# A change to a kernel

A Trainium2 kernel in raw Bass. Each change is traced through the code before it is run; then its result is given, and at the end why.

## The inputs

From the reference program:

~~~python
kernel_name = 'mk_adaln_d1_jaxref_r8_02c83b'
~~~

The reference program's inputs, by name, type and shape:

~~~text
L0_attn_x: float32 [2, 512, 512]
L0_attn_wq: float32 [512, 4096]
L0_attn_wk: float32 [512, 1024]
L0_attn_wv: float32 [512, 1024]
L0_attn_wo: float32 [4096, 512]
L0_ffn_w12: float32 [1024, 512]
L0_ffn_b12: float32 [1024]
L0_ffn_w3: float32 [512, 512]
L0_ffn_b3: float32 [512]
L0_c: float32 [2, 512]
L0_wmod: float32 [512, 3072]
~~~

## The kernel

This version passes the check below. Parts that the changes do not touch are left out, as marked.

~~~python
import concourse.bass as bass
from concourse import mybir
from contextlib import ExitStack
import numpy as np
B, T, HID = 2, 512, 512
H, KV, HD = 32, 8, 128
FF = 512
P = 128
TT = T // P
KC = HID // P
REP = H // KV
EPS = 1e-5
SCALE = 1.0 / float(np.sqrt(HD))
MASKED = -1.0e30
HIGHEST = 3.0e38
SLOTS = B * TT
ORDER = [0, 3, 1, 2]
QT = 4
W32 = P // QT
HALF = HD // 2
PLACES = [2, 4]
CHUNKS = {0: [(0, 1)], 1: [(0, 2)], 2: [(0, 2), (2, 3)], 3: [(0, 2), (2, 4)]}
CHUNKS_BEFORE = [sum(len(CHUNKS[ORDER[r]]) for r in range(s)) for s in range(TT + 1)]
CHUNKS_UNIT = CHUNKS_BEFORE[TT]
ROPE_FIRST = 6
ROPE_GROUP = 10
UNITS = [(u // B, u % B) for u in range(B * (KV - 2))] + [(KV - 2, 0), (KV - 1, 0), (KV - 1, 1), (KV - 2, 1)]
LOAD = [sum(UNITS[v][0] != UNITS[v - 1][0] for v in range(1, u + 1)) for u in range(len(UNITS))]
F_ROWS = 3 * KC
F_SLOTS = [TT * (u + 2) - 2 for u in range(F_ROWS)]
MOVES = 16 * QT
def adaln_block(nc, x, wq, wk, wv, wo, w12, b12, w3, b3, c, wmod, cos_t, sin_t, mask_t, ident_t, out):
    f32, f32r, i32 = mybir.dt.float32, mybir.dt.float32r, mybir.dt.int32
    ALU, ACT = mybir.AluOpType, mybir.ActivationFunctionType
    x_tiles = x.rearrange("b (i p) f -> p (b i) f", p=P)
    out_tiles = out.rearrange("b (i p) f -> p (b i) f", p=P)
    wq_v = wq.rearrange("(k p) n -> p k n", p=P)
    wk_v = wk.rearrange("(k p) n -> p k n", p=P)
    wv_v = wv.rearrange("(k p) n -> p k n", p=P)
    wo_v = wo.rearrange("(h p) n -> p h n", p=P)
    wmod_v = wmod.rearrange("(p k) n -> p k n", p=P)
    w12_v = w12.rearrange("(m p) k -> p m k", p=P)
    w3_v = w3.rearrange("(n p) m -> p n m", p=P)
    spread = nc.dram_tensor("spread_dram", (2, QT, W32, REP, T), f32).ap()
    v_dram = nc.dram_tensor("v_dram", (P, QT, P), f32).ap()
    f_dram = nc.dram_tensor("f_dram", (2, F_ROWS, HID, P), f32).ap()
    gates_dram = nc.dram_tensor("gates_dram", (2, B, HID), f32).ap()
    st = ExitStack()
    with st:
        def sb(name, shape, dt=f32):
            return st.enter_context(nc.sbuf_tensor(name, shape, dt))
        def over(name, shape, dt=f32):
            with nc.sbuf_tensor(name, shape, dt) as t:
                return t
        def sem(name):
            return st.enter_context(nc.semaphore(name))
        cos_sb = sb("cos_sb", [P, T])
        sin_sb = sb("sin_sb", [P, T])
        mask_sb = sb("mask_sb", [P, T])
        ident = sb("ident", [P, P])
        acc = sb("acc", [P, B * TT, HID])
        hT = [sb(f"hT_{s}", [P, KC, B * T], f32r) for s in ("hi", "lo")]
        x4_e1 = over("x4_e1", [P, KC, HID])
        wq_hi_sb = sb("wq_hi_sb", [P, KC, REP * HD], f32r)
        wq_raw = over("wq_raw", [P, KC, REP * HD])
        wq_s = [wq_hi_sb, sb("wq_lo_sb", [P, KC, REP * HD], f32r)]
        x_ring = over("x_ring", [P, TT, HID])
        wk_hi_sb = sb("wk_hi_sb", [P, KC, HD], f32r)
        wk_raw = over("wk_raw", [P, KC, HD])
        wk_s = [wk_hi_sb, sb("wk_lo_sb", [P, KC, HD], f32r)]
        wv_hi_sb = sb("wv_hi_sb", [P, KC, HD], f32r)
        wv_raw = over("wv_raw", [P, KC, HD])
        wv_s = [wv_hi_sb, sb("wv_lo_sb", [P, KC, HD], f32r)]
        wmod_sb = over("wmod_sb", [P, 6, KC, HID])
        wo_hi_sb = sb("wo_hi_sb", [P, REP, HID], f32r)
        wo_raw = over("wo_raw", [P, REP, HID])
        wo_s = [wo_hi_sb, sb("wo_lo_sb", [P, REP, HID], f32r)]
        y_tmp = over("y_tmp", [P, TT, HID])
        attn = [sb(f"attn_{s}", [P, 2, REP * P], f32r) for s in ("hi", "lo")]
        pT, pT_raw = [[None, None], [None, None]], [None, None]
        for par in range(2):
            shape = [P, REP, PLACES[par], P]
            pT[0][par] = sb(f"pT_hi{par}", shape, f32r)
            pT_raw[par] = over(f"pT_raw{par}", shape)
            pT[1][par] = sb(f"pT_lo{par}", shape, f32r)
        wmod_blocks = [wmod_sb[:, (3, 5, 4, 0, 1, 2)[m], :, :] for m in range(6)]
        gate_k = over("gate_k", [P, B, HID])
        kT = [[None, None], [None, None]]
        k_both = [sb(f"k_both{b}", [P, 2, T], f32r) for b in range(B)]
        for b in range(B):
            for s in range(2):
                kT[s][b] = k_both[b][:, s, :]
        v_s = [sb(f"v_{s}", [P, B, TT, HD], f32r) for s in ("hi", "lo")]
        qT = [[None, None], [None, None]]
        x4_e0, x4_y0 = None, None
        for half in range(2):
            for s in range(2):
                if half == 0:
                    home = over(f"x4_{('e0', 'y0')[s]}", [P, KC, HID])
                    x4_e0, x4_y0 = (home, None) if s == 0 else (x4_e0, home)
                qT[s][half] = sb(f"qT_{s}{half}", [P, T // W32, REP, W32], f32r)
        probs = [sb(f"probs{par}", [P, PLACES[par], QT, QT, W32]) for par in range(2)]
        turned = sb("turned", [P, QT, TT, P])
        rope_tmp = sb("rope_tmp", [P, 2, 2, T])
        f_raw = over("f_raw", [P, HID])
        f_hi_sb = sb("f_hi_sb", [P, HID], f32r)
        gate_a0 = over("gate_a0", [P, HID])
        f_blocks = over("f_blocks", [P, HID])
        f_lo_sb = sb("f_lo_sb", [P, HID], f32r)
        cT = sb("cT", [P, B, KC])
        c_exp = sb("c_exp", [P, B, KC])
        c_silu = sb("c_silu", [P, B, KC])
        mod = sb("mod", [P, 6 * KC, B])
        one_plus = sb("one_plus", [P, 2 * KC, B])
        b12T = sb("b12T", [P, 2 * FF // P])
        neg_b1 = sb("neg_b1", [P, FF // P])
        stats = sb("stats", [P, B * TT, 6])
        moments = sb("moments", [P, B * TT, 2])
        rstd = sb("rstd", [P, B * TT, 1])
        var_eps = sb("var_eps", [P, B * TT, 1])
        newton = sb("newton", [P, B * TT, 1])
        shift = sb("shift", [P, B * TT, 1])
        neg_max = sb("neg_max", [P, 2, QT])
        row_sum = sb("row_sum", [P, 2, QT])
        row_inv = sb("row_inv", [P, 2, QT])
        def bank(name):
            return st.enter_context(nc.psum_tensor(name, [P, 512], f32))
        s_banks = [bank(f"s_bank{i}") for i in range(QT)]
        q_bank, x_bank, o_bank, out_bank = bank("q_bank"), bank("x_bank"), bank("o_bank"), bank("out_bank")
        ident_in, tables_in, c_in, b_in = sem("ident_in"), sem("tables_in"), sem("c_in"), sem("b_in")
        mask_in, h_hi_act = sem("mask_in"), sem("h_hi_act")
        x_in, wmod_in = [sem(f"x_in{i}") for i in range(3)], [sem(f"wmod_in{m}") for m in range(6)]
        wmod_half_in = [sem(f"wmod_half_in{m}") for m in range(2)]
        wq_in = [sem(f"wq_in{h}") for h in range(REP)]
        wk_in, wv_in, wo_in = sem("wk_in"), sem("wv_in"), sem("wo_in")
# ... lines 136 to 184 left out
        MODS, TURNED = [0, 1, 3, 4, 5, 2], [0, 1, 3, 4]
# ... lines 186 to 193 left out
        POOL_SUMS = (1, 2)
        PARTS = [(0, 0), (0, 1), (1, 0)]
        def need(eng, s, per, g, off):
            if isinstance(g, int):
                if per * g + off > 0:
                    eng.wait_ge(s, per * g + off)
            elif per + off > 0:
                eng.wait_ge(s, g * per + off)
            else:
                assert per * (KV - 2) + off <= 0
        def tile_of(s):
            return ORDER[s % TT]
        def width(s, t):
            return W32 * (QT * tile_of(s) + t + 1)
        def rope_q_at(s):
            return s + (s > 0) + (s > TT)
        def rope_k_at(s):
            return rope_q_at(s) + 1
        def chunks_to(s):
            return CHUNKS_UNIT * (s // TT) + CHUNKS_BEFORE[s % TT]
        def query_of(s):
            u = (s + 5) // 4
            return u // 2, u % 2, u % 2, (s + 5) % 4
        def rope_rows(n, dims):
            rows = rope_tmp[:, n % 2, 0, :]
            return rows if dims == 2 else rows.rearrange("p (t w) -> p t w", w=W32)
        def row_tile(n):
            return TT * (n // TT) + ORDER[n % TT]
        def x_row(n):
            return f_raw[:, :] if n < 2 else x_ring[:, (n + 2) % TT, :]
        def w12_block(s, k, u):
            return w12T[s][:, (KC * u + k) * P:(KC * u + k + 1) * P]
        def w3_columns(s, m):
            return w3T[s].rearrange("p n (m c) -> p n m c", c=P)[:, :, m, :]
        def fresh(v):
            return 0 < v < len(UNITS) and LOAD[v] != LOAD[v - 1]
        def makes_v(g, s):
            return s == TT - 1 if g == KV - 1 else s % TT == 2
        def batch_of(v):
            return UNITS[v][1]
        def f_row_at(g, s):
            m = SLOTS * g + s
            return F_SLOTS.index(m) if m in F_SLOTS else None
        def slot_rows(par, t, n):
            return probs[par][:, :, :, t, :].rearrange("p a c s -> p (a c) s")[:, n[0]:n[1], :]
        def prob_rows(s, t):
            i, par = tile_of(s), s % 2
            first = QT * (PLACES[par] - 1 - i)
            return slot_rows(par, t, (first, first + QT * i + t + 1))
        block = st.enter_context(nc.Block())
        @block.sync
        def _(sp):
            def load_wmod(m, part=slice(0, KC), done=None):
                sp.dma_start(wmod_blocks[m][:, part, :],
                             wmod_v[:, part, m * HID:(m + 1) * HID]).then_inc(done or wmod_in[m], 16)
            def load_wmod_halves(m):
                load_wmod(m, slice(0, KC // 2), wmod_half_in[m])
                load_wmod(m, slice(KC // 2, KC))
            def load_wq(g, h):
                at = g * (REP * HD) + h * HD
                sp.dma_start(wq_raw[:, :, h * HD:(h + 1) * HD], wq_v[:, :, at:at + HD]).then_inc(wq_in[h], 16)
            def load_wk(g):
                sp.dma_start(wk_raw[:, :, :], wk_v[:, :, g * HD:(g + 1) * HD]).then_inc(wk_in, 16)
            def load_wv(g):
                sp.dma_start(wv_raw[:, :, :], wv_v[:, :, g * HD:(g + 1) * HD]).then_inc(wv_in, 16)
            def load_wo(g):
                sp.dma_start(wo_raw[:, :, :], wo_v[:, g * REP:(g + 1) * REP, :]).then_inc(wo_in, 16)
            def blocks_to_dram(g, s):
                par, i = s % 2, tile_of(s)
                need(sp, blocks_turned, SLOTS, g, s + 1)
                need(sp, pT_in[par], 16 * TT, g, 16 * (s // 2))
                for h in range(REP):
                    sp.dma_start(spread[par, :, :, h, 0:(i + 1) * P].rearrange("c s n -> s c n"),
                                 turned[W32 * h:W32 * (h + 1), :, TT - 1 - i:, :].rearrange("p c a t -> p c (a t)")
                                 ).then_inc(blocks_out, 16)
            def blocks_to_keys(g, s):
                par, i = s % 2, tile_of(s)
                need(sp, blocks_out, MOVES * SLOTS, g, MOVES * (s + 1))
                need(sp, attn_done, SLOTS, g, s - 1)
                sp.dma_start(pT_raw[par][:, :, PLACES[par] - 1 - i:, :].rearrange("p h a t -> p h (a t)"),
                             spread[par, :, :, :, 0:(i + 1) * P].rearrange("c s h n -> (c s) h n")).then_inc(pT_in[par], 16)
            load_wmod_halves(0)
            for i in range(2):
                sp.dma_start(acc[:, 2 * i:2 * i + 2, :], x_tiles[:, 2 * i:2 * i + 2, :]).then_inc(x_in[i], 16)
            load_wmod_halves(1)
            load_wk(0)
            for h in range(2):
                load_wq(0, h)
            sp.dma_start(acc[:, TT:2 * TT, :], x_tiles[:, TT:2 * TT, :]).then_inc(x_in[2], 16)
            for h in range(2, REP):
                load_wq(0, h)
            for dst, src in ((cos_sb, cos_t), (sin_sb, sin_t)):
                sp.dma_start(dst[:, :], src).then_inc(tables_in, 16)
            load_wv(0)
            load_wmod(3)
            sp.dma_start(mask_sb[:, :], mask_t).then_inc(mask_in, 16)
            for m in (4, 5, 2):
                load_wmod(m)
            sp.dma_start(b12T[:, :], b12.rearrange("(m p) -> p m", p=P), allow_slow_non_contiguous=True).then_inc(b_in, 16)
            def load_f_rows(u):
                if u > 0:
                    sp.wait_ge(f_out, MOVES * 2 * u)
                else:
                    sp.wait_ge(gates_out, 16 * 2)
                src = w12_v[:, u, :] if u < 2 * KC else w3_v[:, u - 2 * KC, :]
                sp.dma_start(f_raw[:, :], src).then_inc(f_in, 16)
            def store_v(g, off):
                need(sp, v_turned, 2, g, off)
                need(sp, v_in, 2 * 16, g, 16 * (off - 1))
                for a in range(QT):
                    sp.dma_start(v_dram[:, a, :].rearrange("(c y) n -> y c n", y=W32),
                                 turned[W32 * a:W32 * (a + 1), :, 0, :]).then_inc(v_out, 16)
            def load_v(g, off):
                need(sp, v_out, 2 * MOVES, g, MOVES * off)
                sp.dma_start(turned[:, :, 0, :], v_dram).then_inc(v_in, 16)
            def store_f_rows(u):
                sp.wait_ge(f_lo, u + 1)
                for part, src in enumerate((f_hi_sb, f_lo_sb)):
                    for a in range(QT):
                        rows = slice(W32 * a, W32 * (a + 1))
                        sp.dma_start(f_dram[part, u, :, rows].rearrange("(c r) m -> r c m", r=W32),
                                     src[rows, :].rearrange("r (c m) -> r c m", m=W32).bitcast(f32)).then_inc(f_out, 16)
            def load_w12(m):
                for u in (m, KC + m):
                    for part in range(2):
                        sp.dma_start(w12T[part][:, KC * P * u:KC * P * (u + 1)].rearrange("p (k m) -> p k m", k=KC).bitcast(f32),
                                     f_dram[part, u, :, :].rearrange("(k p) m -> p k m", p=P)).then_inc(w12_in[m], 16)
            def load_gate(a, b):
                sp.dma_start(gate_w[a][b], gates_dram[a, b:b + 1, :].to_broadcast([P, HID])).then_inc(gate_in[a + b * (1 - a) * 2], 16)
            def load_row(n):
                sp.dma_start(x_row(n), x_tiles[:, row_tile(n), :]).then_inc(xr_in[n % TT], 16)
            def group(g, first=False, last=False):
                for s in range(SLOTS):
                    m, r = SLOTS * g + s, s % TT
                    v = m // TT + 2
                    if f_row_at(g, s + 1) is not None:
                        load_f_rows(f_row_at(g, s + 1))
                    if fresh(v):
                        sp.wait_ge(q_proj, REP * (v - 1) + r + 1)
                        load_wq(UNITS[v][0], r)
                        if r == 1:
                            sp.wait_ge(k_proj, v)
                            load_wk(UNITS[v][0])
                        if r == 3:
                            sp.wait_ge(v_proj, v)
                            load_wv(UNITS[v][0])
                    if r == 3 and fresh(m // TT):
                        sp.wait_ge(wo_made, m - 3)
                        load_wo(UNITS[m // TT][0])
                    if g == KV - 2 and s == 6:
                        sp.wait_ge(gates_out, 16 * 2)
                        sp.wait_ge(f_out, MOVES * 2 * F_ROWS)
                        load_gate(0, 0)
                        load_row(0)
                    if s == 0 and last:
                        sp.wait_ge(x_joined, 1)
                        load_row(1)
                    if s == 1 and last:
                        sp.wait_ge(k_proj, B * KV)
                        load_row(2)
                        load_row(3)
                    if s == 3 and last:
                        sp.wait_ge(roped, ROPE_GROUP * KV)
                        load_gate(0, 1)
                    if s == 5 and last:
                        sp.wait_ge(scores_ready, QT * (SLOTS * KV - TT))
                        for b in range(B):
                            load_gate(1, b)
                    if f_row_at(g, s - 2) is not None:
                        store_f_rows(f_row_at(g, s - 2))
                    if not (first and s == 0):
                        blocks_to_keys(g, s - 1)
                    if s == 1 and first:
                        sp.wait_ge(mod_rows, 4)
                        load_wo(0)
                    if s > 0 and makes_v(g, s - 1):
                        load_v(g, 2 + (s - 1) // TT)
                    if s == 4 and last:
                        sp.wait_ge(v_proj, B * KV)
                        load_row(TT)
                        load_row(TT + 1)
                    if s in (4, 5) and last:
                        load_w12(s - TT)
                    if s == 5 and last:
                        load_w12(2)
                    if s == 4 and last:
                        sp.wait_ge(x_joined, TT)
                        load_row(TT + 2)
                        load_row(TT + 3)
                        sp.dma_start(b3_w, b3.rearrange("(a n) -> a n", a=1).to_broadcast([P, HID])).then_inc(b3_in, 16)
                    blocks_to_dram(g, s)
                    if makes_v(g, s):
                        store_v(g, 2 + s // TT)
                    if first and s in (3, 4):
                        a = 4 - s
                        sp.wait_ge(gates_made, s - 2)
                        sp.dma_start(gates_dram[a, :, :], mod_row[(2, 5)[a]]).then_inc(gates_out, 16)
            store_v(0, 1)
            load_v(0, 1)
            group(0, first=True)
            for g in range(1, KV - 1):
                group(g)
            group(KV - 1, last=True)
            blocks_to_keys(KV - 1, SLOTS - 1)
            load_w12(3)
            sp.wait_ge(scores_ready, QT * SLOTS * KV)
            for part in range(2):
                for n in range(KC):
                    sp.dma_start(w3T[part][:, n, :].rearrange("p (m c) -> p m c", m=KC).bitcast(f32),
                                 f_dram[part, 2 * KC + n, :, :].rearrange("(m p) c -> p m c", p=P)).then_inc(w3_in, 16)
            for w in range(B * TT):
                if w < TT or w - TT in POOL_SUMS:
                    sp.wait_ge(y_made_pool, w + 1 if w < TT else TT + POOL_SUMS.index(w - TT) + 1)
                else:
                    sp.wait_ge(y_made, w - TT + 1 - sum(TT + i < w for i in POOL_SUMS))
                sp.dma_start(out_tiles[:, w, :], acc[:, w, :]).then_inc(y_stored, 16)
            sp.wait_ge(y_stored, 16 * B * TT)
        @block.tensor
        def _(pe):
            def product(dst, lhs, rhs, chunks, ready=None):
                todo = [(cc, a, b) for cc in chunks for a, b in PARTS]
                for k, (cc, a, b) in enumerate(todo):
                    if ready is not None and k % len(PARTS) == 0:
                        pe.wait_ge(ready, cc + 1)
                    last = pe.matmul(dst, lhs(a, cc), rhs(b, cc), start=(k == 0), stop=(k == len(todo) - 1))
                return last
            def project_k(b, ready=None):
                product(x_bank[:, :], lambda a, k: wk_s[a][:, k, :],
                        lambda a, k: hT[a][:, k, b * T:(b + 1) * T], range(KC), ready).then_inc(k_proj, 1)
            def first_k():
                for k in range(KC + 1):
                    if k < KC:
                        pe.wait_ge(*((h_hi[0], k + 1) if k < 2 else (h_hi_act, k - 1)))
                        for a in range(2):
                            pe.matmul(x_bank[:, :], wk_s[a][:, k, :], hT[0][:, k, 0:T], start=(k == 0 and a == 0), stop=False)
                    if k >= 1:
                        pe.wait_ge(h_lo[0], k)
                        last = pe.matmul(x_bank[:, :], wk_s[0][:, k - 1, :], hT[1][:, k - 1, 0:T], start=False, stop=(k == KC))
                last.then_inc(k_proj, 1)
            def project_v(b):
                product(x_bank[:, :], lambda a, k: wv_s[a][:, k, :],
                        lambda a, k: hT[a][:, k, b * T:(b + 1) * T], range(KC)).then_inc(v_proj, 1)
            def project_q(dst, b, h, ready=None):
                product(dst, lambda a, k: wq_s[a][:, k, h * HD:(h + 1) * HD],
                        lambda a, k: hT[a][:, k, b * T:(b + 1) * T], range(KC), ready).then_inc(q_proj, 1)
            def slot_query(g, s):
                v, h = (SLOTS * g + s + 5) // TT, (s + 5) % TT
                if not (isinstance(g, int) and g == 0 and s == 0):
                    need(pe, roped, ROPE_GROUP, g, ROPE_FIRST + rope_q_at(s) - (1 if s % TT == 1 else 0))
                pe.wait_ge(wq_lo, REP * LOAD[v] + h + 1)
                project_q(q_bank[:, :], batch_of(v), h)
            def scores(g, s):
                b, i = s // TT, tile_of(s)
                if s % TT == 0:
                    need(pe, rope_lo, ROPE_GROUP, g, (ROPE_FIRST - 1) if s == 0 else ROPE_FIRST + rope_q_at(2) + 1)
                for t in range(QT):
                    need(pe, rows_maxed, QT * SLOTS, g, QT * (s - 1) + t + 1)
                    n = width(s, t)
                    if i == 0:
                        pe.matmul(s_banks[t][:, 0:2 * P].rearrange("p (a n) -> p a n", a=2)[:, :, 0:n], qT[0][b][:, t, :, :],
                                  k_both[b][:, :, 0:n], start=True, stop=False)
                        pe.matmul(s_banks[t][:, 0:n], qT[1][b][:, t, :, :], kT[0][b][:, 0:n],
                                  start=False, stop=True).then_inc(scores_ready, 1)
                    else:
                        product(s_banks[t][:, 0:n], lambda a, _: qT[a][b][:, QT * i + t, :, :],
                                lambda a, _: kT[a][b][:, 0:n], [0]).then_inc(scores_ready, 1)
            def attend(g, s):
                b, i, par = s % SLOTS // TT, tile_of(s), s % 2
                need(pe, attn_lo, SLOTS, g, s)
                if s % TT == 0:
                    need(pe, v_lo, 2, g, (s + SLOTS) // TT - 1)
                for n, (lo, hi) in enumerate(CHUNKS[i]):
                    done = chunks_to(s + SLOTS) - 2 * CHUNKS_UNIT + n + 1
                    for bb, ready in enumerate((pT_hi, pT_lo)):
                        need(pe, ready, 2 * CHUNKS_UNIT, g, done)
# ... lines 469 to 472 left out
                last.then_inc(attn_done, 1)
            def project_out(g, s, dst=None, added=None):
                need(pe, attn_lo, SLOTS, g, s + 1)
                dst = dst or out_bank
                if isinstance(g, int) and g == 0 and s == 0:
                    pe.wait_ge(gates_made, 2)
                need(pe, wo_added, SLOTS, g, s if added is None else added)
                todo = [(h, a, bb) for h in range(REP) for a, bb in PARTS]
                if s % TT == 0:
# ... lines 482 to 492 left out
            def group(g, first=False, last=False):
                for s in range(TT if last else SLOTS):
# ... lines 495 to 501 left out
                    if first and s == 2:
                        modulation_rows(2)
                    if not (last and s == 3):
                        slot_query(g, s)
                    if first and s == 1:
                        pe.wait_ge(roped, ROPE_FIRST + rope_k_at(0) + 1)
                        modulation_rows(5)
                    if s == 3 and not first and not last:
                        project_out(g, s - 4)
                    v = (SLOTS * g + s) // TT + 1
# ... lines 512 to 523 left out
                    if first and s == 3:
                        pe.wait_ge(mod_read, 1)
                    if not (first and s < 3):
                        attend(g, s - 3)
                    if s != 3 and not (first and s < 4):
                        project_out(g, s - 4)
            def last_unit():
# ... lines 531 to 558 left out
            def turn_x(b, chunks):
                for k in chunks:
                    if b == 1:
                        pe.wait_ge(h_ready[0], k + 1)
                    if b == 1 and k == KC - 1:
                        pe.wait_ge(mod_rows_copied, 3)
                    for i in range(TT):
                        last = pe.transpose(s_banks[k][:, i * P:(i + 1) * P],
                                            acc[:, TT * b + i, k * P:(k + 1) * P], ident[:, :])
                    last.then_inc(x_turned, 1)
            def warm(count):
                for _ in range(count):
                    pe.matmul(x_bank[:, :], zeros[:, 0:P], zeros, start=True, stop=True)
            pe.wait_ge(zeros_made, 1)
            warm(3)
            pe.wait_ge(c_ready, 1)
            def modulation_rows(m, part=None):
                for k in range(KC):
                    if part in (None, k * 2 // KC):
                        if k == 0 and part == 0:
                            pe.wait_ge(wmod_half_in[m], 16)
                        elif part is None or k == KC // 2:
                            pe.wait_ge(wmod_in[m], 16)
                        last = pe.matmul(mod_banks[m][0:B, :], c_silu[:, :, k], wmod_blocks[m][:, k, :],
                                         start=(k == 0), stop=(k == KC - 1))
                if part != 0:
                    last.then_inc(mod_rows, 1)
            def turn_rows(m):
                pe.wait_ge(mod_rows_copied, TURNED.index(m) + 1)
                for n in range(KC):
                    at = 2 * (KC * m + n)
                    last = pe.transpose(o_bank[:, at:at + 2], mod_row[m][:, n * P:(n + 1) * P], ident[0:B, 0:B])
                last.then_inc(mod_made, 1)
# ... lines 592 to 624 left out
            def turn_x1(b, chunks):
                pe.wait_ge(x1_normed, TT * (b + 1))
                for k in chunks:
                    if b == 0 and k >= 2:
                        pe.wait_ge(h2_ready, k - 1)
                    if b == 1 and k == 0:
                        pe.wait_ge(x4_made, TT)
                    if b == 1 and k == 2:
                        pe.wait_ge(wo_added, SLOTS * KV)
                    for i in range(TT):
                        last = pe.transpose(ln2_banks[b][k][:, i * P:(i + 1) * P], xn2[:, i, k * P:(k + 1) * P], ident[:, :])
                    last.then_inc(h2_turned, 1)
# ... lines 637 to 683 left out
        def _(dve):
            chain = [0]
            def link(ins):
                chain[0] += 1
                ins.then_inc(dve_chain, 1)
                dve.wait_ge(dve_chain, chain[0])
            def rotate(src, ring):
                a, b = rope_tmp[:, ring, 0, :], rope_tmp[:, ring, 1, :]
                nc.vector.tensor_tensor(a, src[:, :], cos_sb[:, :], ALU.mult)
                nc.vector.tensor_tensor(b[0:HALF, :], src[HALF:HD, :], sin_sb[HALF:HD, :], ALU.mult)
                nc.vector.tensor_tensor(b[HALF:HD, :], src[0:HALF, :], sin_sb[0:HALF, :], ALU.mult).then_inc(roped, 1)
            def rotate_q(g, s):
                n = ROPE_FIRST + rope_q_at(s)
                need(dve, q_proj, SLOTS, g, s + 6)
                need(dve, rope_lo, ROPE_GROUP, g, n - 1)
                rotate(q_bank, n % 2)
            def rotate_k(g, s):
                n = ROPE_FIRST + rope_k_at(s)
                need(dve, k_proj, 2, g, 2 + s // TT)
                need(dve, rope_lo, ROPE_GROUP, g, n - 1)
                rotate(x_bank, n % 2)
# ... lines 705 to 725 left out
            def invert(g, s):
                par = s % 2
                need(dve, exp_done, QT * SLOTS, g, QT * (s + 1))
                need(dve, probs_normed, SLOTS, g, s - 1)
                nc.vector.reciprocal(row_inv[:, par, :], row_sum[:, par, :]).then_inc(inv_ready, 1)
            def turn_blocks(g, s):
                par, i = s % 2, tile_of(s)
                need(dve, probs_normed, SLOTS, g, s + 1)
                need(dve, blocks_out, MOVES * SLOTS, g, MOVES * s)
                if s % TT == 1:
                    need(dve, v_lo, 2, g, 1 + s // TT)
                src = probs[par][:, PLACES[par] - 1 - i:, :, :, :].rearrange("p a c q s -> p a c (q s)")
                dst = turned[:, :, TT - 1 - i:, :].rearrange("p c a t -> p a c t")
                nc.vector.transpose(dst, src).then_inc(blocks_turned, 1)
            def attn_low(g, s):
                need(dve, attn_hi, SLOTS, g, s + 1)
                nc.vector.tensor_tensor(attn[1][:, s % 2, :], o_bank[:, :], attn[0][:, s % 2, :].bitcast(f32),
                                        ALU.subtract).then_inc(attn_lo, 1)
            def turn_v(g, off):
                need(dve, v_proj, 2, g, off)
                nc.vector.transpose(v_blocks, x_bank[:, :].rearrange("p (i c x) -> p i c x", c=QT, x=W32)).then_inc(v_turned, 1)
            def v_low(g, b, off):
                need(dve, v_hi, 2, g, off)
                nc.vector.tensor_tensor(v_parts[1][:, b, :, :, :], v_rows, v_parts[0][:, b, :, :, :].bitcast(f32),
                                        ALU.subtract).then_inc(v_lo, 1)
            def wo_low(n, h):
                dve.wait_ge(wo_hi, REP * n + h + 1)
                nc.vector.tensor_tensor(wo_s[1][:, h, :], wo_raw[:, h, :], wo_s[0][:, h, :].bitcast(f32),
                                        ALU.subtract).then_inc(wo_lo_dve, 1)
            def add_out(g, s, first=False, src=None):
                w = TT * batch_of((SLOTS * g + s) // TT) + tile_of(s)
                src = src or out_bank
                need(dve, wo_made, SLOTS, g, s + 1)
                if first:
                    nc.vector.tensor_copy(acc[:, w, :], src[:, :]).then_inc(wo_added, 1)
                else:
                    nc.vector.tensor_tensor(acc[:, w, :], src[:, :], acc[:, w, :], ALU.add).then_inc(wo_added, 1)
            def group(g, first=False, last=False):
                for s in range(TT if last else SLOTS):
# ... lines 765 to 773 left out
                    if last and s in (1, 2):
                        add_x1(s - 1)
                    elif not (last and s == 3) and not (first and s < 5):
                        add_out(g, s - 5, first=first or (g == 1 and s < 5))
                    if last and s == 3:
# ... lines 779 to 791 left out
                    v = (SLOTS * g + s) // TT
                    if first and s == 3 or r == 0 and not first and (v == 1 or fresh(v - 1)):
                        for n in range(2, REP):
                            wo_low(LOAD[max(v, 1) - 1], n)
                    if not (first and s == 0):
                        turn_blocks(g, s)
                    if r == 0:
                        rotate_k(g, s)
                    if makes_v(g, s):
                        turn_v(g, 2 + s // TT)
                    if not (first and s < 3) and not (last and s == 3):
                        attn_low(g, s - 3)
                    if r == 0:
                        v_low(g, s // TT, 1 + s // TT)
                    if f_row_at(g, s) is not None:
                        turn_f(f_row_at(g, s))
            def last_unit():
                g = KV - 1
# ... lines 810 to 854 left out
            def moments_of(b, done):
                dve.wait_ge(stats_made, TT * done)
                for w in range(TT * b, TT * (b + 1)):
                    last = nc.vector.bn_aggr(moments[:, w, :], stats[:, w, :])
                last.then_inc(moments_ready, 1)
                dve.wait_ge(moments_ready, done)
            def norm_scale(b, done):
                moments_of(b, done)
                w = slice(TT * b, TT * (b + 1))
                v, y, t = var_eps[:, w, :], rstd[:, w, :], newton[:, w, :]
                link(nc.vector.tensor_scalar(v, moments[:, w, 1:2], EPS, None, ALU.add))
                link(nc.vector.tensor_scalar(y.bitcast(i32), v.bitcast(i32), -0.5, float(0x5f3759df), ALU.mult, ALU.add))
                for _ in range(3):
                    link(nc.vector.tensor_tensor(t, y, y, ALU.mult))
                    link(nc.vector.scalar_tensor_tensor(out=t, in0=t, scalar=-0.5, in1=v, op0=ALU.mult, op1=ALU.mult))
                    link(nc.vector.scalar_tensor_tensor(out=y, in0=t, scalar=1.5, in1=y, op0=ALU.add, op1=ALU.mult))
                nc.vector.scalar_tensor_tensor(out=shift[:, w, :], in0=moments[:, w, 0:1], scalar=-1.0, in1=y,
                                               op0=ALU.mult, op1=ALU.mult).then_inc(norm_ready, 1)
            def add_x1(n, src=None):
                s = SLOTS * KV - (3 * TT if n < TT else B * TT) + n
                src = src or out_bank
                w = row_tile(n)
                dve.wait_ge(wo_made, s + 1)
                dve.wait_ge(x_joined, n + 1)
                nc.vector.tensor_tensor(src[:, :], src[:, :], gate_w[0][n // TT], ALU.mult).then_inc(out_gated, 1)
                dve.wait_ge(out_gated, n + 1)
                nc.vector.tensor_tensor(acc[:, w, :], src[:, :], acc[:, w, :], ALU.add).then_inc(wo_added, 1)
            def turn_f(u):
                dve.wait_ge(f_in, 16 * (u + 1))
                if u > 0:
                    dve.wait_ge(f_out, MOVES * 2 * u)
                nc.vector.transpose(f_blocks[:, :], f_raw[:, :]).then_inc(f_turned, 1)
            def x1_stats(n):
                w = row_tile(n)
                dve.wait_ge(wo_added, SLOTS * KV - (3 * TT if n < TT else B * TT) + n + 1)
                nc.vector.bn_stats(stats[:, w, :], acc[:, w, :]).then_inc(stats_made, 1)
            def low_part(parts, at, src, hi, count, done):
                dve.wait_ge(hi, count)
                nc.vector.tensor_tensor(parts[1][at], src, parts[0][at].bitcast(f32), ALU.subtract).then_inc(done, 1)
            def h_low(k):
                low_part(hT, (slice(None), k, slice(T, 2 * T)), h_tmp[1][k], h_hi[1], k + 1, h_lo[1])
            nc.vector.memset(zeros, 0.0).then_inc(zeros_made, 1)
            dve.wait_ge(c_exped, 1)
            link(nc.vector.tensor_scalar(c_exp[:, :, :], c_exp[:, :, :], 1.0, None, ALU.add))
            link(nc.vector.reciprocal(c_silu[:, :, :], c_exp[:, :, :]))
            nc.vector.tensor_tensor(c_silu[:, :, :], c_silu[:, :, :], cT[:, :, :], ALU.mult).then_inc(c_ready, 1)
# ... lines 901 to 914 left out
            def first_rotation(n):
                dve.wait_ge(*((q_proj, n) if n else (k_proj, 1)))
                if n >= 2:
                    dve.wait_ge(rope_lo, n - 1)
                rotate(rope_banks[n], n % 2)
# ... lines 920 to 934 left out
            def read_modulation():
                dve.wait_ge(mod_made, 4)
                link(nc.vector.tensor_copy(mod[:, 3 * KC:5 * KC, :].rearrange("p m b -> p (m b)"), o_bank[:, 6 * KC:10 * KC]))
                nc.vector.tensor_scalar(one_plus[:, KC:2 * KC, :], mod[:, 4 * KC:5 * KC, :], 1.0, None, ALU.add).then_inc(mod_read, 1)
            def gate_rows(m):
                dve.wait_ge(mod_rows, MODS.index(m) + 1)
                dve.wait_ge(mod_made, 4)
                row, x = mod_row[m], mod_banks[m][0:B, :]
                link(nc.vector.tensor_scalar(row, x, 0.0, 0.5, ALU.is_ge, ALU.subtract))
                link(nc.vector.scalar_tensor_tensor(out=x, in0=row, scalar=4.0, in1=x, op0=ALU.mult, op1=ALU.mult))
                nc.vector.scalar_tensor_tensor(out=row, in0=x, scalar=0.5, in1=row, op0=ALU.max,
                                               op1=ALU.mult).then_inc(gates_made, 1)
# ... lines 947 to 950 left out
            def h2_low(b, k):
                dve.wait_ge(h2_hi[b], k + 1)
                nc.vector.tensor_tensor(h2T[1][b][:, k, :], h2_tmp[b][:, k, :], h2T[0][b][:, k, :].bitcast(f32),
                                        ALU.subtract).then_inc(h2_lo[b], 1)
            def gate_up(u):
                b, m = u // TT, u % TT
                e, y = x4_e[b][:, m, :], x4_y[b][:, m, :]
                x1b, x2b = up_banks[u]
                dve.wait_ge(e_made, u + 1)
                link(nc.vector.reciprocal(y, e))
                link(nc.vector.scalar_tensor_tensor(out=e, in0=x1b[:, :], scalar=b12T[:, m:m + 1], in1=y,
                                                    op0=ALU.add, op1=ALU.mult))
                dve.wait_ge(up_made, 2 * (u + 1))
                nc.vector.scalar_tensor_tensor(out=y, in0=x2b[:, :], scalar=b12T[:, KC + m:KC + m + 1], in1=e,
                                               op0=ALU.add, op1=ALU.mult).then_inc(x4_made, 1)
            def finish(b):
                if b == 1:
                    dve.wait_ge(y_made_pool, TT)
                for i in range(TT + 1):
                    if i < TT:
                        dve.wait_ge(down_made, TT * b + i + 1)
                        nc.vector.tensor_tensor(y_tmp[:, i, :], down_banks[b][i][:, :], gate_w[1][b], ALU.mult).then_inc(down_gated, 1)
                    if i >= 1 and b == 1 and i - 1 not in POOL_SUMS:
                        w = TT * b + i - 1
                        dve.wait_ge(down_gated, w + 1)
                        dve.wait_ge(x1_b3, w + 1)
                        nc.vector.tensor_tensor(acc[:, w, :], acc[:, w, :], y_tmp[:, i - 1, :], ALU.add).then_inc(y_made, 1)
# ... lines 978 to 982 left out
        def _(act):
            def split_hi(dst, src, done):
                nc.scalar.activation(dst, src, ACT.Copy).then_inc(done, 1)
            def wq_high(n, h):
                act.wait_ge(wq_in[h], 16 * (n + 1))
                split_hi(wq_s[0][:, :, h * HD:(h + 1) * HD], wq_raw[:, :, h * HD:(h + 1) * HD], wq_hi)
            def wk_high(n):
                act.wait_ge(wk_in, 16 * (n + 1))
                split_hi(wk_s[0][:, :, :], wk_raw[:, :, :], wk_hi)
            def wv_high(n):
                act.wait_ge(wv_in, 16 * (n + 1))
                split_hi(wv_s[0][:, :, :], wv_raw[:, :, :], wv_hi)
            def wo_high(n, h):
                act.wait_ge(wo_in, 16 * (n + 1))
                split_hi(wo_s[0][:, h, :], wo_raw[:, h, :], wo_hi)
            def exponents(g, s):
                par = s % 2
                for t in range(QT):
                    need(act, rows_maxed, QT * SLOTS, g, QT * s + t + 1)
                    rows = prob_rows(s, t)
                    nc.scalar.activation(rows, rows, ACT.Exp, bias=neg_max[:, par, t:t + 1], scale=-1.0,
                                         accum_out=row_sum[:, par, t:t + 1]).then_inc(exp_done, 1)
            def normalise(g, s):
                par = s % 2
                need(act, inv_ready, SLOTS, g, s + 1)
                for t in range(QT):
                    rows = prob_rows(s, t)
                    last = nc.scalar.activation(rows, rows, ACT.Copy, scale=row_inv[:, par, t:t + 1])
                last.then_inc(probs_normed, 1)
            def probs_high(g, s):
                par, i = s % 2, tile_of(s)
                need(act, pT_in[par], 16 * TT, g, 16 * (s // 2 + 1))
                need(act, attn_done, SLOTS, g, s - 1)
                place = PLACES[par] - 1 - i
                for lo, hi in CHUNKS[i]:
                    split_hi(pT[0][par][:, :, place + lo:place + hi, :], pT_raw[par][:, :, place + lo:place + hi, :], pT_hi)
            def rotated_high(g, n, dst):
                need(act, rope_sum, ROPE_GROUP, g, n + 1)
                split_hi(dst, rope_rows(n, len(dst.shape)), rope_hi)
            def q_high(g, s):
                _, ring, _, h = query_of(s)
                if s % TT == 3:
                    need(act, scores_ready, QT * SLOTS, g, QT * (s + 1))
                rotated_high(g, ROPE_FIRST + rope_q_at(s), qT[0][ring][:, :, h, :])
            def k_high(g, s):
                rotated_high(g, ROPE_FIRST + rope_k_at(s), kT[0][(s // TT + 1) % B][:, :])
            def v_high(g, b, off):
                need(act, v_in, 2 * 16, g, 16 * off)
                split_hi(v_parts[0][:, b, :, :, :], v_rows, v_hi)
            def attn_high(g, s):
                need(act, attn_done, SLOTS, g, s + 1)
                need(act, wo_made, SLOTS, g, s - 1)
                split_hi(attn[0][:, s % 2, :], o_bank[:, :], attn_hi)
            def modulate_x(b, k):
                act.wait_ge(x_turned, KC * b + k + 1)
                nc.scalar.activation(h_tmp[b][k], s_banks[k][:, :], ACT.Identity, bias=mod[:, k, b:b + 1],
                                     scale=one_plus[:, k, b:b + 1]).then_inc(h_ready[b], 1)
                if b == 1:
                    act.wait_ge(h_ready[1], k + 1)
                    split_hi(hT[0][:, k, T:2 * T], h_tmp[1][k], h_hi[1])
            def f_high(u):
                act.wait_ge(f_turned, u + 1)
                split_hi(f_hi_sb[:, :], f_blocks[:, :], f_hi)
            def norm_x1(b):
                act.wait_ge(norm_ready, B + b + 1)
                if b == 0:
                    act.wait_ge(rope_lo, ROPE_GROUP * KV)
                if b == 1:
                    act.wait_ge(h2_turned, KC)
                for w in range(TT * b, TT * (b + 1)):
                    nc.scalar.activation(xn2[:, w % TT, :], acc[:, w, :], ACT.Identity, bias=shift[:, w, :],
                                         scale=rstd[:, w, :]).then_inc(x1_normed, 1)
            def group(g, first=False, last=False):
                for s in range(TT if last else SLOTS):
# ... lines 1057 to 1060 left out
                    if first and s == 0:
                        normalise(g, s)
                    if not (last and s == 3):
                        q_high(g, s - 1)
                    if r == 1:
                        k_high(g, s - 1)
                    v = (SLOTS * g + s) // TT
                    if first and s == 3:
                        act.wait_ge(mod_rows, 6)
                    if first and s == 3 or r == 0 and not first and (v == 1 or fresh(v - 1)):
                        for n in range(REP):
                            wo_high(LOAD[max(v, 1) - 1], n)
                    if last and s == 3:
                        attn_high(g, 0)
                    if not (first and s == 0):
                        normalise(g, s)
                    if not (first and s < 2):
                        probs_high(g, s - 2)
                    if not (first and s < 3) and not (last and s == 3):
                        attn_high(g, s - 3)
                    if r == 0:
                        v_high(g, s // TT, 1 + s // TT)
                    if f_row_at(g, s - 1) is not None:
                        f_high(f_row_at(g, s - 1))
                    w = (SLOTS * g + s + SLOTS - 1) // TT
                    if fresh(w):
# ... lines 1087 to 1134 left out
            def copy_rows(m):
                act.wait_ge(mod_rows, MODS.index(m) + 1)
                split_hi(mod_row[m], mod_banks[m][0:B, :], mod_rows_copied)
# ... lines 1138 to 1173 left out
            def modulate_x1(b, chunks):
                if b == 1:
                    act.wait_ge(wo_made, SLOTS * KV)
                for k in range(chunks[0], chunks[-1] + 2):
                    if k in chunks:
                        act.wait_ge(h2_turned, KC * b + k + 1)
                        nc.scalar.activation(h2_tmp[b][:, k, :], ln2_banks[b][k][:, :], ACT.Identity,
                                             bias=mod[:, 3 * KC + k, b:b + 1],
                                             scale=one_plus[:, KC + k, b:b + 1]).then_inc(h2_ready, 1)
                    if k - 1 in chunks:
                        act.wait_ge(h2_ready, KC * b + k)
                        split_hi(h2T[0][b][:, k - 1, :], h2_tmp[b][:, k - 1, :], h2_hi[b])
            def up_exp(u):
                act.wait_ge(up_made, 2 * u + 1)
                nc.scalar.activation(x4_e[u // TT][:, u % TT, :], up_banks[u][0][:, :], ACT.Exp,
                                     bias=neg_b1[:, u % TT:u % TT + 1], scale=-1.0).then_inc(e_exped, 1)
                act.wait_ge(e_exped, u + 1)
                nc.scalar.activation(x4_e[u // TT][:, u % TT, :], x4_e[u // TT][:, u % TT, :], ACT.Copy, bias=1.0).then_inc(e_made, 1)
            def x4_high(u):
                act.wait_ge(x4_made, u + 1)
                split_hi(x4[0][u // TT][:, u % TT, :], x4_y[u // TT][:, u % TT, :], x4_hi)
# ... lines 1195 to 1205 left out
        def _(pool):
            def split_lo(dst, src, hi, done):
                nc.gpsimd.tensor_tensor(dst, src, hi.bitcast(f32), ALU.subtract).then_inc(done, 1)
            def wq_low(n, h):
                pool.wait_ge(wq_hi, REP * n + h + 1)
                cols = slice(h * HD, (h + 1) * HD)
                split_lo(wq_s[1][:, :, cols], wq_raw[:, :, cols], wq_s[0][:, :, cols], wq_lo)
            def wk_low(n):
                pool.wait_ge(wk_hi, n + 1)
                split_lo(wk_s[1][:, :, :], wk_raw[:, :, :], wk_s[0][:, :, :], wk_lo)
            def wv_low(n):
                pool.wait_ge(wv_hi, n + 1)
                split_lo(wv_s[1][:, :, :], wv_raw[:, :, :], wv_s[0][:, :, :], wv_lo)
            def wo_low(n, h):
                pool.wait_ge(wo_hi, REP * n + h + 1)
                split_lo(wo_s[1][:, h, :], wo_raw[:, h, :], wo_s[0][:, h, :], wo_lo)
            def f_low(u):
                pool.wait_ge(f_hi, u + 1)
                split_lo(f_lo_sb[:, :], f_blocks[:, :], f_hi_sb[:, :], f_lo)
            def rotated_sum(g, n):
                a, b = rope_tmp[:, n % 2, 0, :], rope_tmp[:, n % 2, 1, :]
                need(pool, roped, ROPE_GROUP, g, n + 1)
                nc.gpsimd.tensor_tensor(a, a, b, ALU.add).then_inc(rope_sum, 1)
            def rotated_low(g, n, hi, lo):
                need(pool, rope_hi, ROPE_GROUP, g, n + 1)
                split_lo(lo, rope_rows(n, len(lo.shape)), hi, rope_lo)
            def q_low(g, s):
                _, ring, _, h = query_of(s)
                rotated_low(g, ROPE_FIRST + rope_q_at(s), qT[0][ring][:, :, h, :], qT[1][ring][:, :, h, :])
            def k_low(g, s):
                b = (s // TT + 1) % B
                rotated_low(g, ROPE_FIRST + rope_k_at(s), kT[0][b][:, :], kT[1][b][:, :])
            def probs_low(g, s):
                par, i = s % 2, tile_of(s)
                place = PLACES[par] - 1 - i
                for n, (lo, hi) in enumerate(CHUNKS[i]):
                    need(pool, pT_hi, 2 * CHUNKS_UNIT, g, chunks_to(s + SLOTS) - 2 * CHUNKS_UNIT + n + 1)
                    at = slice(place + lo, place + hi)
                    split_lo(pT[1][par][:, :, at, :], pT_raw[par][:, :, at, :], pT[0][par][:, :, at, :], pT_lo)
            def group(g, first=False, last=False):
                for s in range(TT if last else SLOTS):
# ... lines 1247 to 1254 left out
                    v = (SLOTS * g + s) // TT
                    if first and s == 3 or r == 0 and not first and (v == 1 or fresh(v - 1)):
                        for n in range(2):
                            wo_low(LOAD[max(v, 1) - 1], n)
                    if not (first and s < 2):
                        probs_low(g, s - 2)
                    if not (last and s == 3):
                        rotated_sum(g, ROPE_FIRST + rope_q_at(s))
                    if r == 0:
                        rotated_sum(g, ROPE_FIRST + rope_k_at(s))
                    if last and s == 2:
                        join_x(3)
                    if f_row_at(g, s - 1) is not None:
                        f_low(f_row_at(g, s - 1))
                    w = (SLOTS * g + s + SLOTS - 1) // TT
                    if fresh(w):
# ... lines 1271 to 1297 left out
            def join_y(b, i):
                w = TT * b + i
                pool.wait_ge(down_gated, w + 1)
                pool.wait_ge(x1_b3, w + 1)
                nc.gpsimd.tensor_tensor(acc[:, w, :], acc[:, w, :], y_tmp[:, i, :], ALU.add).then_inc(y_made_pool, 1)
            def join_x(n):
                w = row_tile(n)
                pool.wait_ge(wo_added, SLOTS * KV - (4 * TT if n < TT else B * TT) + n % TT + 1)
                pool.wait_ge(gate_in[2 * (n // TT)], 16)
                nc.gpsimd.tensor_tensor(acc[:, w, :], acc[:, w, :], gate_w[0][n // TT], ALU.mult).then_inc(x_gated, 1)
                pool.wait_ge(x_gated, n + 1)
                pool.wait_ge(xr_in[n % TT], 16 * (n // TT + 1))
                nc.gpsimd.tensor_tensor(acc[:, w, :], acc[:, w, :], x_row(n), ALU.add).then_inc(x_joined, 1)
            def q_first(n):
                rotated_low(0, n, qT[0][0][:, :, n - 1, :], qT[1][0][:, :, n - 1, :])
# ... lines 1313 to 1329 left out
            def x4_low(u):
                pool.wait_ge(x4_hi, u + 1)
                at = (u // TT, u % TT)
                split_lo(x4[1][at[0]][:, at[1], :], x4_y[at[0]][:, at[1], :], x4[0][at[0]][:, at[1], :], x4_lo)
            def gate_bias(b):
                if b == 0:
                    pool.wait_ge(norm_ready, B + 1)
                    pool.wait_ge(gate_in[1], 16 * B)
                    pool.wait_ge(b3_in, 16)
                else:
                    pool.wait_ge(gate_b3, 1)
                nc.gpsimd.tensor_tensor(gate_b3_w[b], b3_w, gate_w[1][b], ALU.mult).then_inc(gate_b3, 1)
            def add_bias(w):
                pool.wait_ge(x1_normed, w + 1)
                pool.wait_ge(gate_b3, w // TT + 1)
                nc.gpsimd.tensor_tensor(acc[:, w, :], acc[:, w, :], gate_b3_w[w // TT], ALU.add).then_inc(x1_b3, 1)
# ... lines 1346 to 1362 left out
def rope_tables():
    theta, factor, hi_ff, lo_ff, orig_max = 500000.0, 8.0, 4.0, 1.0, 1024
    inv = 1.0 / theta ** (np.arange(0, HD, 2, dtype=np.float64) / HD)
    wavelen = 2.0 * np.pi / inv
    smooth = (orig_max / wavelen - lo_ff) / (hi_ff - lo_ff)
    scaled = np.where(wavelen > orig_max / lo_ff, inv / factor, inv)
    mid = (wavelen <= orig_max / lo_ff) & (wavelen >= orig_max / hi_ff)
    scaled = np.where(mid, (1 - smooth) * inv / factor + smooth * inv, scaled).astype(np.float32)
    freqs = np.arange(T, dtype=np.float32)[:, None] * scaled[None, :]
    cos, sin = np.cos(freqs).T, np.sin(freqs).T
    return (np.ascontiguousarray(np.concatenate([cos, cos])).astype(np.float32),
            np.ascontiguousarray(np.concatenate([sin, -sin])).astype(np.float32))
def causal_mask():
    mask = np.zeros((P, T), np.float32)
    mask[:, T - W32:] = np.tile(np.triu(np.full((W32, W32), MASKED, np.float32), 1), (REP, 1))
    return mask
_INS = ['L0_attn_x', 'L0_attn_wq', 'L0_attn_wk', 'L0_attn_wv', 'L0_attn_wo', 'L0_ffn_w12', 'L0_ffn_b12',
        'L0_ffn_w3', 'L0_ffn_b3', 'L0_c', 'L0_wmod']
def kernel(**inputs):
# ... lines 1382 to 1389 left out
    for name, a in given:
        arrays[f"in_{name}_dram"] = a
        args.append(nc.dram_tensor(f"in_{name}_dram", a.shape, mybir.dt.from_np(a.dtype), kind="ExternalInput").ap())
    args.append(nc.dram_tensor("out_dram", (B, T, HID), mybir.dt.float32, kind="ExternalOutput").ap())
# ... lines 1394 to 1397 left out
~~~

## The check

Each version is built for the chip and then run in the instruction-level simulator with its race detector on. The run must end, and the outputs must be finite and agree with the reference within bounds. A version can fail by a data race, a semaphore race, a deadlock, NaN or inf, wrong values, a read of memory that it has not written, or a refusal by the build. The simulator fills memory that was never written with NaN and refuses most reads of bytes that still belong to an earlier tile.

## Change 1, to the kernel above

~~~diff
--- before.py
+++ after.py
@@ -27,7 +27,7 @@
 UNITS = [(u // B, u % B) for u in range(B * (KV - 2))] + [(KV - 2, 0), (KV - 1, 0), (KV - 1, 1), (KV - 2, 1)]
 LOAD = [sum(UNITS[v][0] != UNITS[v - 1][0] for v in range(1, u + 1)) for u in range(len(UNITS))]
 F_ROWS = 3 * KC
-F_SLOTS = [TT * (u + 2) - 2 for u in range(F_ROWS)]
+F_SLOTS = [TT * (u + 2) - 3 for u in range(F_ROWS)]
 MOVES = 16 * QT
 def adaln_block(nc, x, wq, wk, wv, wo, w12, b12, w3, b3, c, wmod, cos_t, sin_t, mask_t, ident_t, out):
     f32, f32r, i32 = mybir.dt.float32, mybir.dt.float32r, mybir.dt.int32
~~~

### Trace

1. The diff has one hunk. `F_SLOTS` goes from `TT * (u + 2) - 2` to `TT * (u + 2) - 3`. With TT = 4 and F_ROWS = 12 the list was 6, 10, 14, ..., 50 and becomes 5, 9, 13, ..., 49. Through `f_row_at` it moves `load_f_rows` and `store_f_rows` (sync queue), `turn_f` (vector), `f_high` (scalar) and `f_low` (gpsimd). The buffers are `f_raw`, `f_blocks`/`f_hi_sb`, `f_lo_sb` and `f_dram`; the semaphores are f_in, f_turned, f_hi, f_lo, f_out and gates_out.

2. Positions in the loops. The sync queue loads when `f_row_at(g, s + 1) is not None`, so row u is loaded at slot m = F_SLOTS[u] - 1. Row 0 was loaded at m = 5 and is now loaded at m = 4. The transpose moves from m = 6 to m = 5, the splits from 7 to 6, and the store (`f_row_at(g, s - 2)`) from 8 to 7. The last row, u = 11, is loaded at m = 48, turned at 49, split at 50 and stored at 51. Before, these were 49, 50, 51 and 52.

3. Does the row 0 load still find its wait satisfiable? In `load_f_rows(0)` the branch is `sp.wait_ge(gates_out, 16 * 2)`. The printed increments of gates_out come from `sp.dma_start(gates_dram[a, :, :], mod_row[(2, 5)[a]]).then_inc(gates_out, 16)`, under `if first and s in (3, 4)`. That statement is the last one in the body of the slot loop, on the same sync queue.

4. The sync queue by hand, group 0 with `first=True`:
   - s = 0, 1, 2: `f_row_at(0, s + 1)` asks for 1, 2, 3, none of them in the list. No gate DMA is issued.
   - s = 3: it asks for 4, not in the list. At the end a = 1, the wait is `gates_made` >= 1, and the first gate DMA is issued. gates_out can reach 16.
   - s = 4: it asks for 5, which is F_SLOTS[0], so `load_f_rows(0)` runs as the first statement of the slot. It waits for gates_out >= 32.
   - The second gate DMA (a = 0) is at the end of this same s = 4, after the wait in program order.

   Only 16 has been issued to gates_out when the wait begins. The DMA that would add the other 16 sits behind it on the same sequencer, which does not pass an unmet wait.

5. Could another place supply the missing 16? The prologue of the sync block (weights, x, tables, mask, b12) increments other semaphores, and `store_v(0, 1)` and `load_v(0, 1)` use v_out and v_in. The later wait `sp.wait_ge(gates_out, 16 * 2)` at g = KV - 2, s = 6 agrees with a total of two DMAs. The semaphore's declaration is in left-out lines, but no printed line elsewhere raises it, and the sync block that holds both stores is printed whole.

6. Was this order sound before? With 6 as the first slot, the load stood at s = 5, after the end of s = 4. Both gate DMAs had then been issued, and the wait could be met. The old constant was therefore the earliest in this pattern that places the load past s = 4.

7. What follows from the stop? The sync queue never reaches `blocks_to_keys(0, 3)` or `blocks_to_dram(0, 4)`. `pT_in` for slot 3 therefore never arrives, so `probs_high(0, 3)` on the scalar engine waits for ever, then the attention for that slot. `turn_f(0)` at m = 5 also waits on `f_in` >= 16, which nothing issues. All engines come to rest on waits.

8. Remaining places, briefly. For u > 0 the load waits for `f_out` >= 256·u. The store of row u - 1 is at m = 4u + 3, the load of row u at m = 4u + 4, so the store still precedes it in program order. The spacing of four slots is unchanged, and `turn_f` waits for both f_in and f_out. The late wait for `MOVES * 2 * F_ROWS` at g = 6, s = 6 is m = 54, after the last store at m = 51. These close.

9. Weighing. One fault was found: in slot 4 of the first group the sync queue waits for 32 on gates_out with its own second gate DMA still behind that wait. It does not depend on timing, so every schedule meets it. No race in the printed lines comes before it on account of the change, since the moved load is itself never issued. The forecast is a deadlock.

Verdict before the run: it deadlocks (chance of passing: 2 in 100).

### Result

The version deadlocked.

~~~text
DeadlockException: Deadlock detected!
simulate(): machine quiescent with 17 timeline(s) still parked — deadlock:
  core 0 I-134: parked on SemWait { wait: SyncWait { sync_type: semaphore, id: 194, ant_name: Some("gates_out"), wait_mode: sem_ge_imm, wait_value: Some(32), wait_reg: None }, receive_overhead_ns: 0 }
  core 0 I-1631: parked on SemWait { wait: SyncWait { sync_type: semaphore, id: 180, ant_name: Some("attn_lo"), wait_mode: sem_ge_imm, wait_value: Some(3), wait_reg: None }, receive_overhead_ns: 12 }
  core 0 I-5984: parked on SemWait { wait: SyncWait { sync_type: semaphore, id: 172, ant_name: Some("blocks_out"), wait_mode: sem_ge_imm, wait_value: Some(320), wait_reg: None }, receive_overhead_ns: 11 }
  core 0 I-8200: parked on SemWait { wait: SyncWait { sync_type: semaphore, id: 174, ant_name: Some("pT_in1"), wait_mode: sem_ge_imm, wait_value: Some(32), wait_reg: None }, receive_overhead_ns: 4 }
  core 0 I-9887: parked on SemWait { wait: SyncWait { sync_type: semaphore, id: 175, ant_name: Some("pT_hi"), wait_mode: sem_ge_imm, wait_value: Some(5), wait_reg: None }, receive_overhead_ns: 35 }
[cut]
~~~

## Trying a fix

Steps 4 and 5 of the trace found this fault: the parked `gates_out` wait for 32 is `load_f_rows(0)` at `s = 4`, whose missing 16 come from the `a = 0` DMA behind it. `blocks_out` 320 and `pT_in1` 32 are `turn_blocks(0, 5)` and `probs_high(0, 3)`, starved by it.

~~~diff
--- before.py
+++ after.py
@@ -327,6 +327,4 @@
                     m, r = SLOTS * g + s, s % TT
                     v = m // TT + 2
-                    if f_row_at(g, s + 1) is not None:
-                        load_f_rows(f_row_at(g, s + 1))
                     if fresh(v):
                         sp.wait_ge(q_proj, REP * (v - 1) + r + 1)
@@ -389,4 +387,6 @@
                         sp.wait_ge(gates_made, s - 2)
                         sp.dma_start(gates_dram[a, :, :], mod_row[(2, 5)[a]]).then_inc(gates_out, 16)
+                    if f_row_at(g, s + 1) is not None:
+                        load_f_rows(f_row_at(g, s + 1))
             store_v(0, 1)
             load_v(0, 1)
~~~

With the load at the end of its slot, both gate DMAs precede the wait for 32, and the new `F_SLOTS` stays. For later rows the store of row u - 1 at 4u + 3 still precedes the load at 4u + 4. `turn_f` at 4u + 5 needs nothing from later sync slots. The remaining risk is a buffer view in left-out lines that shares `f_blocks` or `f_lo_sb` and is now overwritten a slot earlier; it looks small. Chance of passing: 90 in 100.

The patched version passed the check.

The run confirms that the moved load ends the deadlock; it was not run on a chip. The patch cures the fault and adds no wait. It gives up the earlier load: the end of slot 4u + 4 is, in sync's order, the start of slot 4u + 5, where the load stood before the change. The transpose, splits and store keep their earlier slots. Another place to mend is the second gate DMA, which could go ahead of the load with its `gates_made` wait; that was not run.

## Why change 1 failed

The rule comes from the code's program order: one queue cannot wait for a DMA that it issues only after the wait. Before the change, the end of slot 4 came ahead of the first load, so both increments of `gates_out` were already issued. The order was held by position alone. A chip would hang too, by the code's program order; not run.

The trace in hindsight. The forecast was right. Step 4 decided it, and step 5 closed the other sources of the increment. Step 7 is false where "`turn_f(0)` at m = 5 also waits on `f_in` >= 16": `turn_blocks(0, 5)` comes earlier in that slot, and the vector queue is parked there on `blocks_out`. Step 8 is false where "the load waits for `f_out` >= 256·u": `MOVES * 2 * u` is 64·2·u = 128u. Its order of store and load still holds, in the patched version too.

To carry over. When a change moves a load earlier in a queue's slot loop, list every wait inside that load and check that, where the same queue issues the awaited increments, it issues all of them in earlier program order, within the slot as well as across slots.
